# A change to a kernel

A Trainium2 kernel in raw Bass. Each change is traced through the code before it is run; then its result is given, and at the end why.

## The reference

~~~python
import numpy as np
import jax
import jax.numpy as jnp
def _softmax(x, axis=-1):
    return jax.nn.softmax(x, axis=axis)
def _gelu(x):
    return jax.nn.gelu(x, approximate=True)
def _silu(x):
    return jax.nn.silu(x)
def _sigmoid(x):
    return jax.nn.sigmoid(x)
def _layernorm(x, axis=-1, eps=1e-05):
    m = jnp.mean(x, axis=axis, keepdims=True)
    v = jnp.var(x, axis=axis, keepdims=True)
    return (x - m) / jnp.sqrt(v + eps)
def _scatter_add(tgt, idx, src, axis=0):
    return tgt.at[idx].add(src)
def _segment_sum(src, seg, n):
    return jax.ops.segment_sum(src, seg, n)
kernel_name = 'mk_recurrent_d1_jaxref_r8_71ec90'
def setup_inputs(seed: int=0):
    np.random.seed(seed)
    _w = jnp.asarray
    def _L0_attn_setup():
        import jax, jax.numpy as jnp
        import numpy as np
        DIM = 128
        DIM_INNER = 256
        B, S = (4, 512)
        def heinsen_associative_scan_log(log_coeffs, log_values):
            a_star = jnp.cumsum(log_coeffs, axis=1)
            log_h0_plus_b_star = jax.lax.cumlogsumexp(log_values - a_star, axis=1)
            return jnp.exp(a_star + log_h0_plus_b_star)
        key = jax.random.key(seed)
        k1, k2, k3 = jax.random.split(key, 3)
        x = jax.random.normal(k1, (B, S, DIM), dtype=jnp.float32)
        W_hg = jax.random.normal(k2, (DIM, 2 * DIM_INNER), dtype=jnp.float32) / np.sqrt(DIM)
        W_out = jax.random.normal(k3, (DIM_INNER, DIM), dtype=jnp.float32) / np.sqrt(DIM_INNER)
        return {'x': x, 'W_hg': W_hg, 'W_out': W_out}
    _L0_attn_in = _L0_attn_setup()
    def _L0_ffn_setup():
        import jax, jax.numpy as jnp
        import numpy as np
        B, S, D = (2, 256, 128)
        E, K, F = (16, 2, 64)
        FS = 128
        key = jax.random.key(seed)
        ks = jax.random.split(key, 8)
        def w(k, shape, fan_in):
            return jax.random.normal(k, shape, jnp.float32) / np.sqrt(fan_in).astype(np.float32)
        return {'x': jax.random.normal(ks[0], (B, S, D), jnp.float32), 'Wr': w(ks[1], (D, E), D), 'Wg': w(ks[2], (E, D, F), D), 'Wu': w(ks[3], (E, D, F), D), 'Wd': w(ks[4], (E, F, D), F), 'Sg': w(ks[5], (D, FS), D), 'Su': w(ks[6], (D, FS), D), 'Sd': w(ks[7], (FS, D), FS)}
    _L0_ffn_in = _L0_ffn_setup()
    _d = {'L0_attn_x': _L0_attn_in['x'], 'L0_attn_W_hg': _L0_attn_in['W_hg'], 'L0_attn_W_out': _L0_attn_in['W_out'], 'L0_ffn_Wr': _L0_ffn_in['Wr'], 'L0_ffn_Wg': _L0_ffn_in['Wg'], 'L0_ffn_Wu': _L0_ffn_in['Wu'], 'L0_ffn_Wd': _L0_ffn_in['Wd'], 'L0_ffn_Sg': _L0_ffn_in['Sg'], 'L0_ffn_Su': _L0_ffn_in['Su'], 'L0_ffn_Sd': _L0_ffn_in['Sd']}
    _x0 = _d['L0_attn_x']
    _d['L0_attn_x'] = jax.random.normal(jax.random.fold_in(jax.random.key(seed), 1), (32, 256, 128), dtype=_x0.dtype)
    del _x0
    return _d
def reference(L0_attn_x, L0_attn_W_hg, L0_attn_W_out, L0_ffn_Wr, L0_ffn_Wg, L0_ffn_Wu, L0_ffn_Wd, L0_ffn_Sg, L0_ffn_Su, L0_ffn_Sd):
    def _L0_attn_ref(x, W_hg, W_out):
        import jax, jax.numpy as jnp
        import numpy as np
        DIM = 128
        DIM_INNER = 256
        B, S = (4, 512)
        def heinsen_associative_scan_log(log_coeffs, log_values):
            a_star = jnp.cumsum(log_coeffs, axis=1)
            log_h0_plus_b_star = jax.lax.cumlogsumexp(log_values - a_star, axis=1)
            return jnp.exp(a_star + log_h0_plus_b_star)
        hg = jnp.einsum('bsd,de->bse', x, W_hg)
        hidden, gate = jnp.split(hg, 2, axis=-1)
        log_z = jax.nn.log_sigmoid(gate)
        log_coeffs = -jax.nn.softplus(gate)
        hidden_log = jnp.log(jax.nn.relu(hidden) + 0.5)
        log_values = hidden_log + log_z
        h = heinsen_associative_scan_log(log_coeffs, log_values)
        out = jnp.einsum('bse,ed->bsd', h, W_out)
        return out
    def _L0_ffn_ref(x, Wr, Wg, Wu, Wd, Sg, Su, Sd):
        import jax, jax.numpy as jnp
        import numpy as np
        B, S, D = (2, 256, 128)
        E, K, F = (16, 2, 64)
        FS = 128
        b, s, d = x.shape
        T = b * s
        xf = x.reshape(T, d)
        shared = jax.nn.silu(xf @ Sg) * (xf @ Su) @ Sd
        probs = jax.nn.softmax(xf @ Wr, axis=-1)
        topk_p, topk_i = jax.lax.top_k(probs, K)
        n_exp = Wr.shape[1]
        cw = jnp.zeros((T, n_exp), x.dtype).at[jnp.arange(T)[:, None], topk_i].add(topk_p)
        def step(acc, ew):
            wg, wu, wd, c = ew
            y = jax.nn.silu(xf @ wg) * (xf @ wu) @ wd
            return (acc + y * c[:, None], None)
        routed, _ = jax.lax.scan(step, jnp.zeros_like(xf), (Wg, Wu, Wd, cw.T))
        return (routed + shared).reshape(b, s, d)
    x = L0_attn_x
    xn = _layernorm(x, axis=-1)
    s = _L0_attn_ref(xn, L0_attn_W_hg, L0_attn_W_out)
    g = _silu(_L0_ffn_ref(xn, L0_ffn_Wr, L0_ffn_Wg, L0_ffn_Wu, L0_ffn_Wd, L0_ffn_Sg, L0_ffn_Su, L0_ffn_Sd))
    x = x + s * g
    return x
_drawn_inputs = setup_inputs
def setup_inputs(seed=0):
    import zlib
    import numpy as np
    out = dict(_drawn_inputs(seed))
    spreads = {}
    factors = {}
    for name, (base, spread) in spreads.items():
        noise = np.random.default_rng([zlib.crc32(name.encode()), seed]).standard_normal(out[name].shape)
        drawn = base * np.exp(spread * noise) if base else spread * noise
        out[name] = jnp.asarray(drawn.astype(out[name].dtype))
    for name, factor in factors.items():
        out[name] = (out[name] * factor).astype(out[name].dtype)
    return out
~~~

## The kernel

This version passes the check below. Parts that the changes do not touch are left out, as marked.

~~~python
from contextlib import ExitStack
import concourse.bass as bass
from concourse import mybir
F32 = mybir.dt.float32
BF16 = mybir.dt.bfloat16
U32 = mybir.dt.uint32
I32 = mybir.dt.int32
ALU = mybir.AluOpType
ACT = mybir.ActivationFunctionType
AX = mybir.AxisListType
P = 128
CT = 512
TT = CT // P
NH = 2
NUP = 6
BLOCK = 4
FIRST = 10
HEAD = 3
XN = 2
NS = 6
# ... lines 21 to 26 stand in the diff
FREE_CHUNKS = 4
BIG = 3.0e38
def gf4_mul(a, b):
    a1, a0, b1, b0 = a >> 1, a & 1, b >> 1, b & 1
    return ((a1 & b0 ^ a0 & b1 ^ a1 & b1) << 1) | (a0 & b0 ^ a1 & b1)
def line_members(line):
    if line >= 16:
        return [4 * (line - 16) + y for y in range(4)]
    return [4 * x + (gf4_mul(line >> 2, x) ^ (line & 3)) for x in range(4)]
# ... lines 36 to 49 left out
LINES = 20
LINE = 6 * P
X, S_OUT, SHARED = slice(0, P), slice(P, 2 * P), slice(2 * P, 3 * P)
W4 = 3 * P
TOKEN = W4 + BLOCK
RSTD = TOKEN + 2
NBIAS = TOKEN + 3
ROW = W4 + 8
def recurrent_moe_block(nc, x, W_front, W_tail, W_lines, out, S, E, F):
    T, D = x.shape
    NCH = T // CT
    NT = NCH * TT
    assert D == P and E == 16 and BLOCK * F == 2 * P and CT == 2 * S and NCH == 16
    CHUNKS = [range(0, FIRST), range(FIRST, NCH)]
    TILES = [range(c.start * TT, c.stop * TT) for c in CHUNKS]
    SLOTS = (T + LINES * P) // P
    PAIRS0 = FULL_TILES // 2
    USED = SLOTS - 1
    WIDTHS = [2] * ((USED - SINGLES) // 2) + [1] * SINGLES
    PAIRS = len(WIDTHS)
    assert sum(WIDTHS) == USED
    def width(n):
        return WIDTHS[n]
# ... lines 73 to 79 stand in the diff
    slots = nc.dram_tensor("slots", (SLOTS * P, ROW), F32, kind="Internal").ap()
    with ExitStack() as ctx:
        def sb(name, shape, dt=F32):
            return ctx.enter_context(nc.sbuf_tensor(name, shape, dt))
        def sem(name):
            return ctx.enter_context(nc.semaphore(name))
        w_front = sb("w_front", [P, E + 4 * P + 2 * P])
# ... lines 87 to 90 left out
        rev = sb("rev", [P, E])
        iota4 = sb("iota4", [P, BLOCK], U32)
        iota_k = sb("iota_k", [P, LINES], U32)
        tile_row = sb("tile_row", [P, 1])
        line_row = sb("line_row", [P, LINES])
# ... lines 96 to 99 left out
        arena = sb("arena", [P, OWN_LINES * LINE + NT * ROW])
        w_lines = arena[:, 0:LINES * LINE]
        xrow = arena[:, OWN_LINES * LINE:].rearrange("p (t w) -> p t w", w=ROW)
        at = OWN_LINES * LINE + FREE_CHUNKS * TT * ROW
        assert LINES * LINE <= at
        def carve(cols):
            nonlocal at
            at += cols
            assert at <= OWN_LINES * LINE + len(TILES[0]) * ROW
# ... lines 109 to 122 left out
        def after_scans(cols):
            nonlocal late
# ... lines 125 to 133 left out
        TB = max(b - a for a, b in BATCHES)
        TG = max(len(t) for t in TILES)
        lg = sb("lg", [P, NT, E])
        m0 = sb("m0", [P, NT])
# ... lines 138 to 144 stand in the diff
        esum = sb("esum", [P, TG])
        eq4 = sb("eq4", [P, 2, TG, BLOCK])
        oh = [sb(f"oh{g}", [P, LINES, len(t) + 1], BF16) for g, t in enumerate(TILES)]
        cum = [sb(f"cum{g}", [P, LINES, len(t) + 1], BF16) for g, t in enumerate(TILES)]
        carry = [sb(f"carry{g}", [P, LINES, len(t) + 1], BF16) for g, t in enumerate(TILES)]
        cnt = sb("cnt", [P, LINES], U32)
        full = sb("full", [P, LINES], U32)
        rem = sb("rem", [P, LINES], U32)
        onesk = sb("onesk", [P, LINES])
        ends = sb("ends", [P, 3, LINES])
        room = sb("room", [P, LINES])
# ... lines 156 to 164 stand in the diff
        le = sb("le", [P, 3, LINES])
        tk = sb("tk", [P, 3])
        toff = sb("toff", [P, 2], I32)
        psum = lambda name, shape: ctx.enter_context(nc.psum_tensor(name, shape, F32))
        p_u = psum("p_u", [P, 4, CT])
        p_xt, p_s, p_sh, p_lg = psum("p_xt", [P, CT]), psum("p_s", [P, CT]), psum("p_sh", [P, CT]), psum("p_lg", [P, CT])
        s_wfront, s_wtail, s_lines = sem("w_front_landed"), sem("w_tail_landed"), sem("line_weights_landed")
# ... lines 172 to 174 left out
        s_xin = [sem(f"x_landed{k}") for k in range(NCH)]
        s_stat, s_mv, s_ve, s_rstd, s_nb, s_norm = (sem("bn_stats_done"), sem("mean_var_ready"), sem("var_eps_ready"),
                                                    sem("rstd_ready"), sem("bias_ready"), sem("normalised"))
        s_xt, s_xTe, s_lg, s_lgc = sem("xT_in_psum"), sem("xT_ready"), sem("logits_in_psum"), sem("logits_copied")
# ... lines 179 to 184 left out
        s_step = sem("routing_step")
        s_shf, s_exp, s_w4 = sem("shifted_ready"), sem("exp_done"), sem("block_weights_ready")
        s_cum, s_pref, s_pos, s_toff = sem("key_counts_ready"), sem("prefix_in_psum"), sem("positions_ready"), sem("tile_keys_ready")
        s_pread, s_p01, s_spot = sem("prefix_read"), sem("probabilities_ready"), sem("spots_marked")
        s_disp = [sem(f"rows_dispatched{k}") for k in range(WINDOW)]
        s_xg = [sem(f"slot_rows_landed{k}") for k in range(RX)]
        s_xs, s_xst, s_xsTe, s_gu, s_sil, s_hg, s_hw = (sem("slots_normalised"), sem("slot_xT_in_psum"), sem("slot_xT_ready"),
# ... lines 192 to 198 left out
        OFF_HG, OFF_S = E, E + 4 * P
        UPS = [OFF_HG + 2 * P, OFF_HG, OFF_HG + 3 * P, OFF_HG + P, OFF_S, OFF_S + P]
        LATE_PARTS = FREE_CHUNKS
        LATE = (LINES - OWN_LINES) // LATE_PARTS
        assert WINDOW == TT and LATE * LINE * LATE_PARTS <= FREE_CHUNKS * TT * ROW and LATE * LINE <= TT * ROW
        BLANK_BY_DVE = 6
        WARM = 5
        blank = arena[:, 0:SLOTS // 4 * ROW].rearrange("p (n w) -> p n w", w=ROW)
# ... lines 207 to 213 stand in the diff
        def _(sp):
            def load_x(c):
                sp.dma_start(xrow[:, c * TT:(c + 1) * TT, X], x_tiles[c]).then_inc(s_xin[c], 16)
            def load_slots(n):
                if n == 0:
                    for k in range(WINDOW):
                        sp.wait_ge(s_disp[k], 16 * (len(TILES[0]) // WINDOW))
# ... lines 221 to 226 stand in the diff
                rows = slots[first_tile(n) * P:(first_tile(n) + m) * P]
                sp.dma_start(xg[:, n % RX, 0:m], rows.rearrange("(h p) w -> p h w", p=P)).then_inc(s_xg[n % RX], 16)
            sp.dma_start(xrow[:, 0:TT // 2, X], x_tiles[0][:, 0:TT // 2]).then_inc(s_xin[0], 16)
            for c in range(1, NCH):
                load_x(c)
            sp.wait_ge(s_blank, 3)
            for q in range(4):
                rows = slots[q * SLOTS * P // 4:(q + 1) * SLOTS * P // 4]
                sp.dma_start(rows.rearrange("(p n) w -> p (n w)", p=P), arena[:, 0:SLOTS // 4 * ROW]).then_inc(s_init, 16)
            sp.wait_ge(s_init, 64)
            half = OWN_LINES // 2 * LINE
            for k in range(2):
                sp.dma_start(w_lines[:, k * half:(k + 1) * half], W_lines[:, k * half:(k + 1) * half]).then_inc(s_lines, 16)
# ... lines 240 to 247 stand in the diff
                sp.wait_ge(s_out[k], 16 * sum(width(n) for n in range(k, PAIRS, RX)))
        @block.gpsimd
        def _(pool):
# ... lines 251 to 260 left out
            def rstd_first(c):
# ... lines 262 to 264 left out
                nc.gpsimd.tensor_tensor(var_eps[:, :], meanvar[:, c, :, 1], eps[:, :], ALU.add).then_inc(s_ve, 1)
                pool.wait_ge(s_ve, c + 1)
                nc.gpsimd.tensor_tensor(xrow[:, c * TT:(c + 1) * TT, RSTD], var_eps[:, :], minus_half[:, :], ALU.pow)\
                  .then_inc(s_rstd, 1)
            def rstd_of(c):
# ... lines 270 to 273 left out
                nc.gpsimd.tensor_tensor(var_eps[:, :], meanvar[:, k, :, 1], eps[:, :], ALU.add).then_inc(s_ve, 1)
                nc.gpsimd.tensor_tensor(minus_mean[:, :], meanvar[:, k, :, 0], minus_one[:, :], ALU.mult).then_inc(s_ve, 1)
                pool.wait_ge(s_ve, HEAD + 2 * (c - HEAD + 1))
                nc.gpsimd.tensor_tensor(xrow[:, c * TT:(c + 1) * TT, RSTD], var_eps[:, :], minus_half[:, :], ALU.pow)\
                  .then_inc(s_rstd, 1)
                pool.wait_ge(s_rstd, c + 1)
                rows = xrow[:, c * TT:(c + 1) * TT]
                nc.gpsimd.tensor_tensor(rows[:, :, NBIAS], minus_mean[:, :], rows[:, :, RSTD], ALU.mult).then_inc(s_nb, 1)
            nc.gpsimd.memset(ones[:, :], 1.0).then_inc(s_const, 1)
            nc.gpsimd.iota(rev[:, :], [[-1, E]], base=E, channel_multiplier=0,
                           allow_small_or_imprecise_dtypes=True).then_inc(s_const, 1)
            nc.gpsimd.iota(iota4[:, :], [[1, BLOCK]], base=0, channel_multiplier=0).then_inc(s_const, 1)
            nc.gpsimd.iota(iota_k[:, :], [[1, LINES]], base=0, channel_multiplier=0).then_inc(s_const, 1)
            nc.gpsimd.iota(tile_row[:, :], [[0, 1]], base=0, channel_multiplier=P,
                           allow_small_or_imprecise_dtypes=True).then_inc(s_const, 1)
            nc.gpsimd.iota(line_row[:, :], [[P, LINES]], base=0, channel_multiplier=0,
# ... lines 290 to 303 left out
            nc.gpsimd.iota(xrow[:, :, TOKEN:TOKEN + 2].bitcast(U32), [[P, NT], [0, 2]], base=0, channel_multiplier=1)\
# ... lines 305 to 308 left out
            nc.gpsimd.iota(blank[:, :, TOKEN:].bitcast(U32), [[0, SLOTS // 4], [0, ROW - TOKEN]], base=T, channel_multiplier=0)\
              .then_inc(s_blank, 1)
            def dispatch(t):
                if t >= WINDOW:
                    pool.wait_ge(s_disp[t % WINDOW], 16 * (t // WINDOW))
                index = bass.IndirectOffsetOnAxis(pos[:, t:t + 1], 0)
                pool.indirect_dma_start(slots, index, xrow[:, t], None).then_inc(s_disp[t % WINDOW], 16)
            def store_out(n):
                pool.wait_ge(s_o, n + 1)
                for h in range(width(n)):
# ... lines 319 to 335 stand in the diff
                for k, part in enumerate(PARTS[0]):
                    if t == part[0]:
                        pool.wait_ge(s_pos, k + 1)
# ... lines 339 to 345 stand in the diff
                    if t - TILES[1].start == part[0]:
                        pool.wait_ge(s_pos, len(PARTS[0]) + k + 1)
                if t % TT == 0:
# ... lines 349 to 353 left out
        def _(act):
            act.dma_start(xrow[:, TT // 2:TT, X], x_tiles[0][:, TT // 2:]).then_inc(s_xin[0], 16)
# ... lines 356 to 359 left out
            def normalise(c):
# ... lines 361 to 365 left out
                for t in range(TT):
                    row = xrow[:, c * TT + t]
# ... lines 368 to 402 left out
            def exponentials(g):
                t = TILES[g]
                act.wait_ge(s_shf, g + 1)
                nc.scalar.activation(lg[:, t.start:t.stop], lg[:, t.start:t.stop], ACT.Exp)
                nc.scalar.activation(p01[:, 1, t.start:t.stop], p01[:, 1, t.start:t.stop], ACT.Exp).then_inc(s_exp, 1)
            def normalise_slots(n):
# ... lines 409 to 415 left out
                last.then_inc(s_xs, 1)
# ... lines 417 to 441 left out
            for i in range(NCH):
                rec_in(i, 0)
                for c in read(i)[:-1]:
                    copy_xT(c)
# ... lines 446 to 451 stand in the diff
                shared_silu(i)
                if 1 <= i < NCH - 1:
# ... lines 454 to 463 stand in the diff
            copy_down(NCH - 1)
            copy_slot_xT(1)
            for n in range(PAIRS):
# ... lines 467 to 480 left out
        def _(dve):
            steps = 0
            def ln_stats(c):
                k = c % NS
                dve.wait_ge(s_xin[c], 16 if c else 32)
                for t in range(TT):
                    last = nc.vector.bn_stats(stats[:, k, t], xrow[:, c * TT + t, X])
# ... lines 488 to 494 left out
            def normalise_first(c):
                rows = xrow[:, c * TT:(c + 1) * TT]
                dve.wait_ge(s_rstd, c + 1)
                nc.vector.scalar_tensor_tensor(out=rows[:, :, NBIAS], in0=meanvar[:, c, :, 0], scalar=-1.0,
                                               in1=rows[:, :, RSTD], op0=ALU.mult, op1=ALU.mult).then_inc(s_nb, 1)
# ... lines 500 to 507 left out
            def copy_logits(chunks):
                a, b = chunks[0], chunks[-1] + 1
                dve.wait_ge(s_lg, b)
                nc.vector.tensor_copy(lg[:, a * TT:b * TT].rearrange("p t e -> p (t e)"), p_lg[:, 0:(b - a) * TT * E])\
                  .then_inc(s_lgc, b - a)
            def rec_scan(c, j):
# ... lines 514 to 516 left out
                nc.vector.scalar_tensor_tensor(out=rec_v[:, j], in0=rec_v[:, j], scalar=0.5, in1=rec_z[:, j],
                                               op0=ALU.add, op1=ALU.mult).then_inc(s_v, 1)
# ... lines 519 to 533 left out
            def first_of(q, source, best, which):
# ... lines 535 to 542 left out
                nc.vector.tensor_tensor(eq[:, 0:n], eq[:, 0:n], revs, ALU.mult).then_inc(s_step, 1)
# ... lines 544 to 547 left out
            def route_top(q):
                nonlocal steps
                a, b = BATCHES[q]
                n = b - a
                revs = rev[:, :].rearrange("p (t e) -> p t e", t=1).to_broadcast([P, n, E])
                dve.wait_ge(s_lgc, b // TT)
                first_of(q, lg[:, a:b], m0, 0)
                nc.vector.tensor_tensor(eq[:, 0:n], revs, per_expert(r01[:, 0, a:b], n), ALU.is_equal).then_inc(s_step, 1)
                dve.wait_ge(s_step, steps + 1)
                nc.vector.scalar_tensor_tensor(out=lg2[:, 0:n], in0=eq[:, 0:n], scalar=-BIG, in1=lg[:, a:b],
                                               op0=ALU.mult, op1=ALU.add).then_inc(s_step, 1)
                steps += 2
                dve.wait_ge(s_step, steps)
            def route_second(q):
                a, b = BATCHES[q]
                first_of(q, lg2[:, 0:b - a], m1, 1)
            def route_keys(g):
# ... lines 565 to 570 left out
                nc.vector.tensor_scalar(i01[:, :, a:b], r01[:, :, a:b], -1.0, float(E), ALU.mult, ALU.add).then_inc(s_step, 1)
# ... lines 572 to 576 left out
                nc.vector.tensor_scalar(both, d, 4.0, 2.0, ALU.is_lt, ALU.mult).then_inc(s_step, 1)
# ... lines 578 to 582 left out
                nc.vector.tensor_tensor(place[:, :, a:b], i01[:, :, a:b],
                                        d.rearrange("p (k t) -> p k t", k=1).to_broadcast([P, 2, n]),
# ... lines 585 to 602 left out
            def shift_logits(g):
                t = TILES[g]
                a, b, n = t.start, t.stop, len(t)
                nc.vector.tensor_tensor(p01[:, 1, a:b], m1[:, a:b], m0[:, a:b], ALU.subtract)
                nc.vector.tensor_tensor(lg[:, a:b], lg[:, a:b], per_expert(m0[:, a:b], n), ALU.subtract).then_inc(s_shf, 1)
            def probabilities(g):
                nonlocal steps
                t = TILES[g]
                a, b, n = t.start, t.stop, len(t)
                if g:
                    dve.wait_ge(s_w4, g)
                fours = iota4[:, :].rearrange("p (k t w) -> p k t w", k=1, t=1).to_broadcast([P, 2, n, BLOCK])
                spots = place[:, :, a:b].rearrange("p k (t w) -> p k t w", w=1).to_broadcast([P, 2, n, BLOCK])
                nc.vector.tensor_tensor(eq4[:, :, 0:n], fours, spots, ALU.is_equal).then_inc(s_step, 1)
                dve.wait_ge(s_exp, g + 1)
                nc.vector.tensor_reduce(esum[:, 0:n], lg[:, a:b], AX.X, ALU.add).then_inc(s_step, 1)
                dve.wait_ge(s_step, steps + 2)
                nc.vector.reciprocal(p01[:, 0, a:b], esum[:, 0:n]).then_inc(s_step, 1)
# ... lines 621 to 626 stand in the diff
                a, b, n = t.start, t.stop, len(t)
                lines = iota_k[:, :].rearrange("p (l t) -> p l t", t=1).to_broadcast([P, LINES, n])
                keys = key[:, a:b].rearrange("p (l t) -> p l t", l=1).to_broadcast([P, LINES, n])
                nc.vector.tensor_tensor(oh[g][:, :, 1:n + 1], lines, keys, ALU.is_equal).then_inc(s_step, 1)
                steps += 1
                dve.wait_ge(s_step, steps)
                nc.vector.tensor_tensor_scan(cum[g][:, :, :].rearrange("p l t -> p (l t)"),
                                             carry[g][:, :, :].rearrange("p l t -> p (l t)"),
                                             oh[g][:, :, :].rearrange("p l t -> p (l t)"), 0.0, ALU.mult, ALU.add)\
                  .then_inc(s_cum, 1)
            def key_bases(g):
                nonlocal steps
                width = PARTS[g][0][1] - PARTS[g][0][0]
                counts = p_lg[:, LINES * width:LINES * (width + 1)]
                dve.wait_ge(s_pref, 1 if g == 0 else len(PARTS[0]) + 1)
                if g == 0:
                    nc.vector.tensor_scalar(cnt[:, :], counts, 0.0, None, ALU.add).then_inc(s_step, 1)
                    dve.wait_ge(s_step, steps + 1)
                    nc.vector.tensor_scalar(full[:, :], cnt[:, :], 7, 7, ALU.logical_shift_right, ALU.logical_shift_left)\
                      .then_inc(s_step, 1)
                    nc.vector.tensor_scalar(rem[:, :], cnt[:, :], P - 1, None, ALU.bitwise_and).then_inc(s_step, 1)
                    dve.wait_ge(s_step, steps + 3)
                    nc.vector.tensor_tensor_scan(ends[:, 0], onesk[:, :], full[:, :], 0.0, ALU.mult, ALU.add).then_inc(s_step, 1)
                    dve.wait_ge(s_step, steps + 4)
                    nc.vector.tensor_tensor(base[:, :], ends[:, 0], full[:, :], ALU.subtract).then_inc(s_step, 1)
                    nc.vector.tensor_scalar(fresh[:, :], line_row[:, :], ends[:, 0, LINES - 1:LINES], None, ALU.add)\
                      .then_inc(s_step, 1)
                    nc.vector.tensor_scalar(room[:, :], full[:, :], 0.0, None, ALU.add).then_inc(s_step, 1)
                    dve.wait_ge(s_step, steps + 7)
                    nc.vector.tensor_tensor(delta[:, :], fresh[:, :], ends[:, 0], ALU.subtract).then_inc(s_step, 1)
                    nc.vector.tensor_scalar(ends[:, 1], fresh[:, :], float(P), None, ALU.add).then_inc(s_step, 1)
                    steps += 9
                else:
                    nc.vector.scalar_tensor_tensor(out=cnt[:, :], in0=counts, scalar=float(P - 1), in1=rem[:, :],
                                                   op0=ALU.add, op1=ALU.add).then_inc(s_step, 1)
                    nc.vector.tensor_scalar(room[:, :], rem[:, :], -1.0, float(P), ALU.mult, ALU.add).then_inc(s_step, 1)
                    nc.vector.tensor_tensor(base[:, :], fresh[:, :], rem[:, :], ALU.add).then_inc(s_step, 1)
                    dve.wait_ge(s_step, steps + 3)
                    nc.vector.tensor_scalar(full[:, :], cnt[:, :], 7, 7, ALU.logical_shift_right, ALU.logical_shift_left)\
                      .then_inc(s_step, 1)
                    dve.wait_ge(s_step, steps + 4)
                    nc.vector.tensor_scalar(full[:, :], full[:, :], float(P), float(P), ALU.max, ALU.subtract).then_inc(s_step, 1)
                    dve.wait_ge(s_step, steps + 5)
                    nc.vector.tensor_tensor_scan(ends[:, 2], onesk[:, :], full[:, :], ends[:, 1, LINES - 1:LINES],
                                                 ALU.mult, ALU.add).then_inc(s_step, 1)
                    dve.wait_ge(s_step, steps + 6)
                    nc.vector.tensor_tensor(delta[:, :], ends[:, 2], full[:, :], ALU.subtract).then_inc(s_step, 1)
                    dve.wait_ge(s_step, steps + 7)
                    nc.vector.scalar_tensor_tensor(out=delta[:, :], in0=delta[:, :], scalar=float(-P), in1=fresh[:, :],
                                                   op0=ALU.add, op1=ALU.subtract).then_inc(s_step, 1)
                    steps += 8
                dve.wait_ge(s_step, steps)
            def tile_keys(g):
                nonlocal steps
                n = 3 if g else 1
                nc.vector.tensor_scalar(le[:, 0:n], ends[:, 0:n], tile_row[:, :], None, ALU.is_le).then_inc(s_step, 1)
                dve.wait_ge(s_step, steps + 1)
                nc.vector.tensor_reduce(tk[:, 0:1], le[:, 0:n].rearrange("p k l -> p (k l)"), AX.X, ALU.add).then_inc(s_step, 1)
                steps += 2
                dve.wait_ge(s_step, steps)
                if g:
                    for k in range(1, 3):
                        nc.vector.tensor_scalar(tk[:, k:k + 1], tk[:, 0:1], float(k * LINES), float(-LINES),
                                                ALU.is_ge, ALU.mult).then_inc(s_step, 1)
                    dve.wait_ge(s_step, steps + 2)
                    for k in range(1, 3):
                        nc.vector.tensor_tensor(tk[:, 0:1], tk[:, 0:1], tk[:, k:k + 1], ALU.add).then_inc(s_step, 1)
                        dve.wait_ge(s_step, steps + 2 + k)
                    steps += 4
                nc.vector.tensor_scalar(toff[:, g:g + 1], tk[:, 0:1], float(LINES - 1), float(LINE), ALU.min, ALU.mult)\
                  .then_inc(s_toff, 1)
            def positions(g, k):
                nonlocal steps
                a, b = PARTS[g][k]
                n, t0 = b - a, TILES[g].start
                dve.wait_ge(s_pref, (len(PARTS[0]) if g else 0) + k + 1)
                def per_tile(v):
                    return v[:, :].rearrange("p (l t) -> p l t", t=1).to_broadcast([P, LINES, n])
                prefix = p_lg[:, 0:LINES * n].rearrange("p (l t) -> p l t", l=LINES)
                rank, extra = ptmp[:, :, 0:n], moved[:, :, 0:n]
                nc.vector.tensor_tensor(extra, prefix, per_tile(room), ALU.subtract).then_inc(s_step, 1)
                nc.vector.tensor_tensor(rank, prefix, per_tile(base), ALU.add).then_inc(s_pread, 1)
                dve.wait_ge(s_step, steps + 1)
                nc.vector.scalar_tensor_tensor(out=extra, in0=extra, scalar=0.0, in1=per_tile(delta), op0=ALU.is_ge,
                                               op1=ALU.mult).then_inc(s_step, 1)
                dve.wait_ge(s_step, steps + 2)
                dve.wait_ge(s_pread, (len(PARTS[0]) if g else 0) + k + 1)
                nc.vector.tensor_tensor(rank, rank, extra, ALU.add).then_inc(s_step, 1)
                dve.wait_ge(s_step, steps + 3)
                nc.vector.tensor_tensor(rank, rank, oh[g][:, :, 1 + a:1 + b], ALU.mult).then_inc(s_step, 1)
                steps += 4
                dve.wait_ge(s_step, steps)
                nc.vector.tensor_reduce(pos[:, t0 + a:t0 + b], rank.rearrange("p l t -> p t l"), AX.X, ALU.max)\
                  .then_inc(s_pos, 1)
            def block_gated(n):
# ... lines 722 to 726 left out
                nc.vector.tensor_tensor(hg[:, 0:m], p_u[:, b:b + m, 2 * P:4 * P], sil[:, n % 2, 0:m], ALU.mult).then_inc(s_hg, 1)
            def block_weighted(n):
# ... lines 729 to 732 left out
                for h in range(width(n)):
                    weight = xg[:, n % RX, h, W4:W4 + BLOCK].rearrange("p (b f) -> p b f", f=1).to_broadcast([P, BLOCK, F])
                    last = nc.vector.tensor_tensor(hw[:, n % 2, h].rearrange("p (b f) -> p b f", b=BLOCK),
                                                   hg[:, h].rearrange("p (b f) -> p b f", b=BLOCK), weight, ALU.mult)
                last.then_inc(s_hw, 1)
            def add_shared(n):
# ... lines 739 to 741 left out
                nc.vector.tensor_tensor(shared, p_s[:, 0:m * P].rearrange("p (h d) -> p h d", h=m), shared, ALU.add)\
                  .then_inc(s_ffn, 1)
            def out_rows(n):
                dve.wait_ge(s_gate, n + 1)
                dve.wait_ge(s_xs, n + 1)
                rows = xg[:, n % RX, 0:width(n)]
                nc.vector.tensor_tensor(rows[:, :, SHARED], rows[:, :, SHARED], rows[:, :, S_OUT], ALU.mult).then_inc(s_sg, 1)
                dve.wait_ge(s_sg, n + 1)
                nc.vector.tensor_tensor(rows[:, :, X], rows[:, :, X], rows[:, :, SHARED], ALU.add).then_inc(s_o, 1)
# ... lines 751 to 756 left out
            normalise_first(1)
            ln_stats(HEAD)
            normalise_first(2)
# ... lines 760 to 778 stand in the diff
                if i == 12:
                    count_keys(1)
                if i == 13:
                    key_bases(1)
                for c in STATS.get(i, []):
# ... lines 784 to 789 left out
                rec_scan(i, 1)
                if i == 0:
                    ln_stats(HEAD + 2)
# ... lines 793 to 812 stand in the diff
                    add_shared(n - 2)
                block_weighted(n)
                if n >= 2:
# ... lines 816 to 821 left out
        def _(pe):
# ... lines 823 to 829 left out
            def logits(chunks):
                first = chunks[0]
                pe.wait_ge(s_xTe, chunks[-1] + 1)
# ... lines 833 to 839 stand in the diff
                        last = nc.tensor.matmul(p_lg[:, at:at + E], xT[:, c % XB, t * P:(t + 1) * P], w_front[:, 0:E],
                                                start=True, stop=True)
                last.then_inc(s_lg, len(chunks))
            def up(c, q):
# ... lines 844 to 859 left out
            def rec_down(c):
                pe.wait_ge(s_scan, NH * (c + 1))
                if c == 0:
                    pe.wait_ge(s_wtail, 16)
                if c >= 1:
                    pe.wait_ge(s_se, c)
                for t in range(TT):
                    for j in range(NH):
                        last = nc.tensor.matmul(p_s[:, t * P:(t + 1) * P], rec_h[:, c % 2, j, t * P:(t + 1) * P],
                                                w_tail[:, j * P:(j + 1) * P], start=j == 0, stop=j == NH - 1)
                last.then_inc(s_ds, 1)
            def shared_down(c):
                pe.wait_ge(s_gated, c + 1)
                if c >= 1:
                    pe.wait_ge(s_she, c)
                for t in range(TT):
                    last = nc.tensor.matmul(p_sh[:, t * P:(t + 1) * P], prod[:, c % 2, t * P:(t + 1) * P],
                                            w_tail[:, NH * P:], start=True, stop=True)
                last.then_inc(s_dsh, 1)
            def prefix(g, k):
                a, b = PARTS[g][k]
                n, total = b - a, len(TILES[g])
# ... lines 882 to 888 stand in the diff
                nc.tensor.matmul(target, tri[:, :], oh[g][:, :, 1 + a:1 + b], start=True, stop=False)
                last = nc.tensor.matmul(target, ones[:, :], cum[g][:, :, a:b], start=False, stop=True)
                if k == 0:
                    last = nc.tensor.matmul(p_lg[:, LINES * n:LINES * (n + 1)], ones[:, :],
                                            cum[g][:, :, total:total + 1], start=True, stop=True)
                last.then_inc(s_pref, 1)
            def slot_transpose(n):
                pe.wait_ge(s_xs, n + 1)
                if n == 0:
                    pe.wait_ge(s_xTe, NCH)
                else:
                    pe.wait_ge(s_xsTe, n)
                for h in range(width(n)):
                    last = nc.tensor.transpose(p_xt[:, h * P:(h + 1) * P], xs[:, n % 2, h], ident[:, :])
                last.then_inc(s_xst, 1)
            line_at = {}
            def load_keys(n):
                g = 0 if n < PAIRS0 else 1
                if n in (0, PAIRS0):
                    pe.wait_ge(s_toff, g + 1)
                for h in range(width(n)):
                    tile = first_tile(n) + h
                    line_at[tile] = nc.tensor.value_load(toff[tile:tile + 1, g:g + 1], min_val=0, max_val=(LINES - 1) * LINE)
# ... lines 912 to 918 stand in the diff
                    pe.wait_ge(s_gated, NCH)
                else:
                    pe.wait_ge(s_hg, n - 1)
                for h in range(width(n)):
                    last = nc.tensor.matmul(p_u[:, n % 2 * 2 + h], xsT[:, n % 2, h * P:(h + 1) * P],
                                            w_lines[:, bass.DynSlice(line_at[first_tile(n) + h], 4 * P)], start=True, stop=True)
                last.then_inc(s_gu, 1)
            def hidden_transpose(n):
                pe.wait_ge(s_hw, n + 1)
                if n == 0:
                    pe.wait_ge(s_she, NCH)
# ... lines 930 to 936 left out
            def slot_down(n):
                pe.wait_ge(s_hTe, n + 1)
                if n == 0:
                    pe.wait_ge(s_se, NCH)
                else:
                    pe.wait_ge(s_ffn, n)
                for h in range(width(n)):
                    at = line_at.pop(first_tile(n) + h)
                    for b in range(2):
                        last = nc.tensor.matmul(p_s[:, h * P:(h + 1) * P], hT[:, n % 2, 2 * h + b],
                                                w_lines[:, bass.DynSlice(at + (4 + b) * P, P)], start=b == 0, stop=b == 1)
# ... lines 948 to 953 left out
            for i in range(NCH):
                up(i, 0)
                if i == 13:
                    prefix(1, 0)
                up(i, 1)
                if i == 0:
                    logits([0])
# ... lines 961 to 964 left out
                if i >= 1:
                    rec_down(i - 1)
                    shared_down(i - 1)
                for c in read(i)[-1:]:
                    transpose_x(c)
                if i == 6:
                    prefix(0, 0)
                if i == 14:
                    prefix(1, 1)
                up(i, 4)
# ... lines 975 to 988 stand in the diff
            for n in range(1, PAIRS):
                if n + 1 < PAIRS:
                    slot_transpose(n + 1)
# ... lines 992 to 1001 left out
def kernel(**inputs):
# ... lines 1003 to 1009 left out
    E, _, F = given["L0_ffn_Wg"].shape
# ... lines 1011 to 1014 left out
    members = [line_members(k) for k in range(LINES)]
    laid_out = [
# ... lines 1017 to 1020 left out
        ("W_lines", _np.concatenate([part for m in members for part in (
# ... lines 1022 to 1033 left out
~~~

## The check

Each version is built for the chip and then run in the instruction-level simulator with its race detector on. The run must end, and the outputs must be finite and agree with the reference within bounds. A version can fail by a data race, a semaphore race, a deadlock, NaN or inf, wrong values, a read of memory that it has not written, or a refusal by the build. The simulator fills memory that was never written with NaN and refuses most reads of bytes that still belong to an earlier tile.

## Change 1, to the kernel above

~~~diff
--- before.py
+++ after.py
@@ -21,6 +21,7 @@
 XB = 8
 RX = 10
 SINGLES = 7
+AHEAD = 4
 WINDOW = 4
 FULL_TILES = 20
 OWN_LINES = 12
@@ -73,7 +74,7 @@
     def first_tile(n):
         return sum(WIDTHS[:n])
     assert SLOTS % 4 == 0 and FULL_TILES * P <= len(TILES[0]) * P - LINES * (P - 1)
-    BATCHES = [(0, 12), (12, 20), (20, 28), (28, 36), (36, 40), (40, 52), (52, 64)]
+    BATCHES = [(0, 20), (20, 36), (36, 40), (40, 64)]
     PARTS = [[(0, 8), (8, 24), (24, 40)], [(0, 12), (12, 24)]]
     x_tiles = x.rearrange("(c t p) d -> c p t d", p=P, t=TT)
     out_tiles = out.rearrange("(c t p) d -> c p t d", p=P, t=TT)
@@ -138,7 +139,6 @@
         m1 = sb("m1", [P, NT])
         r01 = sb("r01", [P, 2, NT])
         i01 = sb("i01", [P, 2, NT], U32)
-        k_a, k_b, k_c, k_d, k_e = (sb(f"k_{n}", [P, TG], U32) for n in "abcde")
         key = sb("key", [P, NT], U32)
         place = sb("place", [P, 2, NT], U32)
         p01 = sb("p01", [P, 2, NT])
@@ -156,9 +156,10 @@
         base = sb("base", [P, LINES])
         delta = sb("delta", [P, LINES])
         fresh = sb("fresh", [P, LINES])
-        TP = max(b - a for part in PARTS for a, b in part)
+        TP = max(max(b - a for part in PARTS for a, b in part), -(-TB * E // LINES))
         moved = sb("moved", [P, LINES, TP])
         ptmp = sb("ptmp", [P, LINES, TP])
+        k_a, k_b, k_c, k_d, k_e = (ptmp.rearrange("p l t -> p (l t)")[:, n * TG:(n + 1) * TG].bitcast(U32) for n in range(5))
         eq = moved.rearrange("p l t -> p (l t)")[:, 0:TB * E].rearrange("p (t e) -> p t e", e=E)
         lg2 = ptmp.rearrange("p l t -> p (l t)")[:, 0:TB * E].rearrange("p (t e) -> p t e", e=E)
         pos = sb("pos", [P, NT], U32)
@@ -207,7 +208,7 @@
         READ = {i: [2 * i + 1, 2 * i + 2] for i in range(6)} | {i: [i + 7] for i in range(6, NCH - 7)}
         EARLY_LOGITS = READ[5][-1] + 1
         LATE_LOGITS = list(range(EARLY_LOGITS, NCH))
-        STATS = {1: [6, 7], 2: [8, 9], 3: [10, 11, 12], 4: [13, 14], 5: [15]}
+        STATS = {1: [6, 7, 8, 9], 2: [10], 3: [11, 12, 13, 14], 4: [15]}
         def read(i):
             return READ.get(i, [])
         @block.sync
@@ -221,6 +222,8 @@
                 if n == PAIRS0:
                     for k in range(WINDOW):
                         sp.wait_ge(s_disp[k], 16 * (NT // WINDOW))
+                if AHEAD <= n < PAIRS0:
+                    sp.wait_ge(s_xs, n - AHEAD + 1)
                 if n >= RX:
                     sp.wait_ge(s_out[n % RX], 16 * sum(width(k) for k in range(n % RX, n, RX)))
                 m = width(n)
@@ -240,8 +243,12 @@
             for k in range(LATE_PARTS):
                 for j in range(WINDOW):
                     sp.wait_ge(s_disp[j], 16 * (k + 1))
-                part = slice((OWN_LINES + k * LATE) * LINE, (OWN_LINES + (k + 1) * LATE) * LINE)
-                sp.dma_start(w_lines[:, part], W_lines[:, part]).then_inc(s_lines, 16)
+                for line in range(OWN_LINES + k * LATE, OWN_LINES + (k + 1) * LATE):
+                    if line % LATE:
+                        for j in range(WINDOW // 2):
+                            sp.wait_ge(s_disp[j], 16 * (k + 2))
+                    part = slice(line * LINE, (line + 1) * LINE)
+                    sp.dma_start(w_lines[:, part], W_lines[:, part]).then_inc(s_lines, 16)
             for n in range(PAIRS):
                 load_slots(n)
             for k in range(RX):
@@ -319,17 +326,16 @@
                     index = bass.IndirectOffsetOnAxis(xg[:, n % RX, h, TOKEN:TOKEN + 1].bitcast(U32), 0)
                     pool.indirect_dma_start(out, index, xg[:, n % RX, h, X], None, bounds_check=T - 1, oob_is_err=False)\
                         .then_inc(s_out[n % RX], 16)
-            def block_weights(g):
-                t = TILES[g]
-                a, b, n = t.start, t.stop, len(t)
-                pool.wait_ge(s_p01, g + 1)
-                weights = p01[:, :, a:b].rearrange("p k (t w) -> p k t w", w=1).to_broadcast([P, 2, n, BLOCK])
-                nc.gpsimd.tensor_tensor(eq4[:, :, 0:n], eq4[:, :, 0:n], weights, ALU.mult).then_inc(s_spot, 1)
-                pool.wait_ge(s_spot, g + 1)
-                nc.gpsimd.tensor_tensor(xrow[:, a:b, W4:W4 + BLOCK], eq4[:, 0, 0:n], eq4[:, 1, 0:n], ALU.add).then_inc(s_w4, 1)
+            def first_weights():
+                b = len(TILES[0])
+                pool.wait_ge(s_p01, 1)
+                weights = p01[:, :, 0:b].rearrange("p k (t w) -> p k t w", w=1).to_broadcast([P, 2, b, BLOCK])
+                nc.gpsimd.tensor_tensor(eq4[:, :, 0:b], eq4[:, :, 0:b], weights, ALU.mult).then_inc(s_spot, 1)
+                pool.wait_ge(s_spot, 1)
+                nc.gpsimd.tensor_tensor(xrow[:, 0:b, W4:W4 + BLOCK], eq4[:, 0, 0:b], eq4[:, 1, 0:b], ALU.add).then_inc(s_w4, 1)
             for c in range(HEAD + 2, NCH):
                 rstd_of(c)
-            block_weights(0)
+            first_weights()
             pool.wait_ge(s_w4, 1)
             pool.wait_ge(s_init, 64)
             for t in TILES[0]:
@@ -339,7 +345,6 @@
                 if t % TT == 0:
                     pool.wait_ge(s_she, t // TT + 1)
                 dispatch(t)
-            block_weights(1)
             pool.wait_ge(s_w4, 2)
             for t in TILES[1]:
                 for k, part in enumerate(PARTS[1]):
@@ -446,6 +451,10 @@
                 rec_in(i, 1)
                 for c in read(i)[-1:]:
                     copy_xT(c)
+                if i == 6:
+                    exponentials(0)
+                if i == 12:
+                    exponentials(1)
                 if i == NCH - 1:
                     copy_down(i - 1)
                     normalise_slots(0)
@@ -454,10 +463,6 @@
                     copy_down(i - 1)
                 for c in read(i + 1):
                     normalise(c)
-                if i == 5:
-                    exponentials(0)
-                if i == 11:
-                    exponentials(1)
             copy_slot_xT(0)
             for n in range(1, 3):
                 normalise_slots(n)
@@ -621,6 +626,15 @@
                 steps += 3
                 dve.wait_ge(s_step, steps)
                 nc.vector.tensor_tensor(p01[:, 1, a:b], p01[:, 1, a:b], p01[:, 0, a:b], ALU.mult).then_inc(s_p01, 1)
+            def late_weights():
+                nonlocal steps
+                a, b, n = TILES[1].start, TILES[1].stop, len(TILES[1])
+                weights = p01[:, :, a:b].rearrange("p k (t w) -> p k t w", w=1).to_broadcast([P, 2, n, BLOCK])
+                dve.wait_ge(s_p01, 2)
+                nc.vector.tensor_tensor(eq4[:, :, 0:n], eq4[:, :, 0:n], weights, ALU.mult).then_inc(s_step, 1)
+                steps += 1
+                dve.wait_ge(s_step, steps)
+                nc.vector.tensor_tensor(xrow[:, a:b, W4:W4 + BLOCK], eq4[:, 0, 0:n], eq4[:, 1, 0:n], ALU.add).then_inc(s_w4, 1)
             def count_keys(g):
                 nonlocal steps
                 t = TILES[g]
@@ -760,19 +774,16 @@
             copy_logits([0])
             dve.wait_ge(s_const, CONSTS)
             for i in range(NCH):
-                if 1 <= i <= 5:
-                    route_top(i - 1)
-                    route_second(i - 1)
+                if i in (2, 4, 5):
+                    route_top(i // 2 - 1 + i % 2)
+                    route_second(i // 2 - 1 + i % 2)
                 if i == 5:
                     shift_logits(0)
                 if i == 6:
                     count_keys(0)
-                if i == 9:
-                    route_top(5)
-                    route_second(5)
                 if i == 10:
-                    route_top(6)
-                    route_second(6)
+                    route_top(3)
+                    route_second(3)
                 if i == 11:
                     shift_logits(1)
                     route_keys(1)
@@ -793,20 +804,21 @@
                 if i <= 5:
                     copy_logits(read(i))
                 if i == 6:
+                    key_bases(0)
                     probabilities(0)
                 shared_gated(i)
-                if i == 6:
-                    key_bases(0)
-                if 6 <= i <= 8:
-                    positions(0, i - 6)
-                if i == 9:
+                if i in (6, 7, 9):
+                    positions(0, (i - 5) // 2 if i > 7 else i - 6)
+                if i == 8:
                     copy_logits(LATE_LOGITS)
                 if i == 12:
+                    tile_keys(0)
                     probabilities(1)
                 if 13 <= i <= 14:
                     positions(1, i - 13)
-            for g in range(2):
-                tile_keys(g)
+                if i == 13:
+                    late_weights()
+            tile_keys(1)
             for n in range(PAIRS):
                 block_gated(n)
                 if n >= 2:
@@ -833,7 +845,7 @@
                 if first >= 1:
                     pe.wait_ge(s_lgc, first)
                 if first == EARLY_LOGITS:
-                    pe.wait_ge(s_pos, len(PARTS[0]))
+                    pe.wait_ge(s_pos, 2)
                 for c in chunks:
                     for t in range(TT):
                         at = ((c - first) * TT + t) * E
@@ -882,7 +894,7 @@
                 pe.wait_ge(s_cum, g + 1)
                 if g == 0 and k == 0:
                     pe.wait_ge(s_const, CONSTS)
-                pe.wait_ge(s_lgc, NCH if g else EARLY_LOGITS)
+                pe.wait_ge(s_lgc, NCH if g or k == 2 else EARLY_LOGITS)
                 if g or k:
                     pe.wait_ge(s_pos, len(PARTS[0]) * g + k)
                 target = p_lg[:, 0:LINES * n]
@@ -912,7 +924,7 @@
             def gate_up(n):
                 pe.wait_ge(s_xsTe, n + 1)
                 if n == 0:
-                    pe.wait_ge(s_lines, 16 * (2 + LATE_PARTS))
+                    pe.wait_ge(s_lines, 16 * (2 + LATE_PARTS * LATE))
                     pe.wait_ge(s_relu, NH * NCH)
                 elif n == 1:
                     pe.wait_ge(s_silu, NCH)
@@ -975,14 +987,16 @@
                 up(i, 5)
                 if i <= 5:
                     logits(read(i))
-                if i in (7, 8):
-                    prefix(0, i - 6)
+                if i == 7:
+                    prefix(0, 1)
+                if i == 8:
+                    logits(LATE_LOGITS)
                 if i == 9:
-                    logits(LATE_LOGITS)
+                    prefix(0, 2)
+            rec_down(NCH - 1)
+            slot_transpose(0)
+            shared_down(NCH - 1)
             load_keys(0)
-            slot_transpose(0)
-            rec_down(NCH - 1)
-            shared_down(NCH - 1)
             slot_transpose(1)
             gate_up(0)
             load_keys(1)
~~~

### Trace

1. Hunks in order.
 - `AHEAD = 4` added; `BATCHES` goes from seven entries to four.
 - The five `k_*` tensors become U32 views of `ptmp`; `TP` grows.
 - `STATS` runs earlier.
 - SP: `load_slots` gains an `s_xs` wait; late line weights go out one line per DMA on `s_lines`.
 - Pool: `block_weights` becomes `first_weights`; the second group moves to DVE `late_weights` (`eq4`, `xrow`, `s_w4`).
 - ACT: `exponentials` moves to i == 6 and i == 12.
 - DVE: routing, `key_bases(0)`, `positions`, `copy_logits(LATE_LOGITS)` and `tile_keys` move.
 - PE: `logits` waits for `s_pos` 2, `prefix` for k == 2 waits for `s_lgc` NCH, `gate_up` has a new `s_lines` total, the prefix and logits places move, and the tail is reordered.

2. Sizes. `TB` = 64 − 40 = 24 and 24·16 = 384. `TP` = max(16, ceil(384/20) = 20) = 20, so `moved` and `ptmp` hold 400 floats each. `eq` and `lg2` use 384, and the `k_*` views use 5·40 = 200. Space per partition rises by 2·80·4 = 640 bytes and falls by 5·40·4 = 800, a net decrease. `bitcast(U32)` of a 4-byte slice keeps alignment and has precedent on `xrow`.

3. Do the `k_*` views clobber a live `lg2` or `rank`? `lg2` is last read in `route_second(2)` (i = 5) and `route_second(3)` (i = 10). `rank` lives inside `positions`, which runs at i = 6, 7, 9, 13, 14. `route_keys(1)` runs at i = 11, after `route_second(3)` and before `positions(1, 0)`. The call of `route_keys(0)` is not printed, but `count_keys(0)` at i = 6 consumes `key`, so it lies after batch 2 of i = 5 and before that. All users sit on the DVE queue, which is strict FIFO. The `k_*` consumers inside `route_keys` are partly left out; what they publish, `key` and `place`, has its own storage.

4. Routing batches. The index `i // 2 - 1 + i % 2` gives 0, 1, 2 for i = 2, 4, 5. Batch 0 waits for `s_lgc` 5; chunk 0 plus `read(0)` and `read(1)` make 5 by the end of i = 1. Batch 1 needs 9, reached at the end of i = 3. Batch 2 needs 10 and 11 have been copied after i = 4. Batch 3 needs 16; `copy_logits(LATE_LOGITS)` at i = 8 supplies it before i = 10.

5. `STATS`. Every chunk from 6 to 15 is still listed once, in ascending order, none later than before. With `NS = 6`, `ln_stats(9)` reuses the slot of chunk 3 and `ln_stats(14)` that of chunk 8. The reuse wait is in left-out lines. Could it hang? The Pool's `rstd_of(c)` needs only statistics of chunk c, issued earlier on DVE, so slot 8 is freed from statistics made at i = 1. No cycle appears.

6. PSUM `p_lg`. Chain to trace: `prefix(0, 0)` at PE i = 6 waits for `s_cum` 1 and `s_lgc` 13. `EARLY_LOGITS` is 13, and `copy_logits(read(5))` brings 13 at i = 5. `key_bases(0)` then reads columns 160:180, and `positions(0, 0)` raises `s_pos` to 1. `prefix(0, 1)` at i = 7 waits for 1 and writes 320 columns; `positions(0, 1)` raises it to 2.
 `logits([13, 14, 15])` at i = 8 waits for `s_pos` 2 and writes 192 columns, which DVE copies at i = 8. `prefix(0, 2)` at i = 9 waits for `s_lgc` 16 (the `k == 2` case) and `s_pos` 2; `positions(0, (9 - 5) // 2 = 2)` follows. `prefix(1, 0)` waits for `s_pos` 3. `s_pref` thus counts 1 to 5 in the order the DVE waits expect. Each bank reuse has a wait between PE and DVE.

7. Deadlock around i = 6: DVE `key_bases(0)` now precedes `probabilities(0)` and `shared_gated(6)`. `prefix(0, 0)` is issued before `up(6, 4)`, so it does not need `shared_gated(6)`; the `shared_down(5)` before it needs `s_gated` 6, given at i = 5. `exponentials(0)` sits behind `copy_xT(13)`, whose transpose PE issues just before `prefix(0, 0)`, and waits for `s_shf` 1 from i = 5. At i = 12 `exponentials(1)` waits for `s_shf` 2 from i = 11. The cycle suspected is absent.

8. `logits` at i = 8 needs `s_xTe` 16. `read(8)` is `[15]`: PE transposes chunk 15 in i = 8 and ACT copies it in the same trip, before its `shared_silu(8)`. DVE's copy comes after `shared_gated(8)`. This closes.

9. Weights of the second group. `probabilities(1)` at i = 12 waits for `s_w4` 1, so the Pool has finished with `eq4`. `late_weights` at i = 13 waits for `s_p01` 2; its `eq4` input was covered by `steps + 2` and the reciprocal by `steps + 3`. The product is awaited through `s_step` before the add, which matters because the Trainium skill's VectorE page says DRAIN does not make a same-engine read-after-write safe.
 Is `s_w4`, now raised by two engines, a semaphore race? The DVE increment follows DVE's own wait for 1, so values 1 and 2 have fixed authors. The removed `s_p01` wait for group 1 on Pool is replaced by `pool.wait_ge(s_w4, 2)`, which precedes every `TILES[1]` dispatch.

10. Line DMAs. `LATE` = 8/4 = 2. Line 12 + 2k starts 1536k floats into `xrow`, each row being 392. The pair k ends at 1536(k + 1), within tiles 0 to 4k + 3 (1568(k + 1)). The retained wait for 16(k + 1) on all four `s_disp` covers those reads. The extra wait for 16(k + 2) on two semaphores peaks at 80, meaning tiles 16 and 17 of 40, reachable. `dispatch` waits for the previous DMA on each semaphore, so partial counts do not mix. Eight DMAs plus two give 160, matching `16 * (2 + LATE_PARTS * LATE)`.

11. `AHEAD`: `load_slots(4)` needs `s_xs` 1 and `load_slots(9)` needs 6. Slot n is normalised from load n, always four loads back, and slots 0 to 3 have no such wait. No loop arises.

12. `tile_keys(0)` at i = 12 reads `ends[:, 0:1]`, written at i = 6; `key_bases(1)` writes only `ends[:, 2]`. `le` and `tk` are reused later in DVE order. `toff` columns 0 and 1 are disjoint bytes, and `load_keys(0)` waits for `s_toff` 1.

13. PE tail. `rec_down(15)` needs `s_se` 15, from `copy_down(14)`, which ACT issues before `normalise_slots(0)`. `slot_transpose(0)` needs `s_xs` 1, hence the 40 dispatches of group 0, whose last `s_she` wait is 10; `shared_down(15)` is not in that chain. `copy_slot_xT(0)` on ACT then gets its transpose, and `slot_transpose(1)` gets `s_xsTe` 1. `load_keys(0)` still precedes `gate_up(0)`, which uses `line_at`.

14. Weighing. No fault was found. The riskiest new access is the `xrow` write of `late_weights` on DVE against the Pool's dispatch DMAs, closed by `pool.wait_ge(s_w4, 2)`; next is the reuse of `p_lg` by the late logits, closed by `pe.wait_ge(s_pos, 2)` and the new `s_lgc` wait. The unseen bodies of `route_keys` and `ln_stats` leave some doubt. The version is expected to pass.

Verdict before the run: it passes the check (chance of passing: 86 in 100).

### Result

The version passed the check.

## Why change 1 passed

A near version produced NaN or inf:

~~~text
NonfiniteError: dt.float32@p01_set+104:[[128, 128], [1, 24]]_acted has 1449 nonfinite elements, 47.16796875%
~~~

From that version to this one:

~~~diff
--- before.py
+++ after.py
@@ -782,10 +782,9 @@
                 if i == 6:
                     count_keys(0)
-                if i == 9:
+                if i == 10:
                     route_top(3)
-                if i == 10:
                     route_second(3)
+                if i == 11:
                     shift_logits(1)
-                if i == 11:
                     route_keys(1)
                 if i == 12:
~~~

The easiest break is the shared storage of `ptmp`. Both `lg2` and the `rank` of `positions` are views of it. `route_top(3)` writes `lg2`, and `route_second(3)` reads it through `first_of(q, lg2[:, 0:b - a], m1, 1)`. Here both stand under `if i == 10:`, after `positions(0, 2)` at i = 9 and before `route_keys(1)` at i = 11, whose `k_*` views are also in `ptmp`. No other user of `ptmp` runs between the write and the read.

The near version ran `route_top(3)` at i = 9 and `route_second(3)` at i = 10. Later in i = 9, `positions(0, 2)` wrote ranks over most of `lg2`, so `m1` took row positions as logits. `shift_logits(1)` then formed `m1 - m0`, and `exponentials(1)` overflowed for large positions (the overflow is likely; the message gives only the count). The message fits: offset 104 = 64 + 40 is `p01[:, 1, 40:64]`, 128 × 24 = 3072 elements, of which 1449 are nonfinite.

The rule comes from the code: two names over the same bytes need lifetimes that do not overlap. Queue order and the `s_step` waits make the overwrite orderly, so the run ended in nonfinite values and the message names no race.

On a chip. No chip run of this version is shown, and a pass in the simulator leaves that open.

The trace in hindsight. The forecast was right. Step 3 decided it: it places `route_second(3)` at i = 10 and `rank` at i = 6, 7, 9, 13, 14. It tested the `k_*` views, though, and never said outright that `route_top(3)` must follow `positions(0, 2)`; step 14 named other accesses as the riskiest.

Step 5 is false in "slot 8 is freed": `NS = 6`, so chunk 8 uses slot 2, as does chunk 14. Step 5 also rests on the left-out reuse wait and on the partly printed `rstd_of`. Steps 3 and 11 lean on left-out bodies of `route_keys` and `normalise_slots`.

The pass settles, for the simulator, the doubts about those unseen bodies and the moved waits.

To carry over. When scratch tensors become views of one buffer, or a routing step moves between loop trips, list each view's write and last read in program order and check that no other view over the same bytes is written in between.
